# GroupNorm, routed expert 3x3 convolution, BatchNorm, SiLU, residual, sign convolution

A Trainium2 kernel in raw Bass, and a series of changes to it. Each change is traced through the code, then its result is given.

The kernel handles 16 images of 128 channels, with all of `x` resident in `X`, and spreads each image's work over the five queues. The scalar engine computes statistics, normalised images and SiLU, the vector engine mixes expert weights and does the transforms of the tiled convolution, and the tensor engine runs group sums and convolutions into PSUM. Image 0 takes a direct 3x3 convolution, and later images take a six-point transform along the rows. A second group normalisation feeds a sign-weight convolution in two fp16 parts, whose output is added to the stored residual by an accumulating DMA, or, for the last two images, to the residual in `X` by the vector engine. Per-image buffers alternate by parity, and counted semaphores such as `y_ready`, `h_ready`, `logits_ready` and `h_stored` order every hand-over.

## The inputs

The reference program's inputs, by name, type and shape:

~~~text
x: float32 [16, 128, 32, 32]
L0_conv_w_route: float32 [4, 128]
L0_conv_b_route: float32 [4]
L0_conv_w_experts: float32 [4, 128, 128, 3, 3]
L0_conv_bn_gamma: float32 [128]
L0_conv_bn_beta: float32 [128]
L0_conv_bn_mean: float32 [128]
L0_conv_bn_var: float32 [128]
L1_conv_W: float32 [128, 128, 3, 3]
~~~

## The kernel

This version passes the check below.

~~~python
from contextlib import ExitStack
import numpy as np
import concourse.bass as bass
from concourse import mybir
F32 = mybir.dt.float32
F16 = mybir.dt.float16
I32 = mybir.dt.int32
ALU = mybir.AluOpType
ACT = mybir.ActivationFunctionType
B, C, H, W = 16, 128, 32, 32
E, K = 4, 3
HW = H * W
GSIZE = 4
PH = H + 2
KCO = K * C
BANK = 512
GN_EPS = 1e-5
BN_EPS = 1e-5
ACT_SCALE = 256.0
ROOT_HW = 32.0
TILES, TROWS = H // 4, 4
POINTS = 6
M1, M2, P1, P2, P0, PINF = range(POINTS)
INVERSE_SCALE = -1.0 / 6.0
K_ZERO, K_INF = -1.5, -6.0
G0, G2, G1 = 0, 1, 2
KX_ORDER = (1, 0, 2)
TAP_ORDER = (4, 3, 5, 1, 0, 2, 7, 6, 8)
MID, IN = 0, 1
LAG = 3
CHAINS = B + LAG
LATE = 2
WARM = (9, 8)
P_GAMMA, P_BETA, P_MEAN, P_VAR, P_WROUTE, P_BROUTE, P_COLS = 0, 1, 2, 3, 4, 8, 12
def build(nc, x, w_experts, w_sign, params, out):
    x_v = x.rearrange("b c h w -> b c (h w)")
    out_v = out.rearrange("b c h w -> b c (h w)")
    we_v = w_experts.rearrange("p k e x o -> p k e (x o)")
    x_halves = x.rearrange("b c (s h) w -> b s c (h w)", s=2)
    ws_v = w_sign.rearrange("p y x o -> p (y x o)")
    with ExitStack() as ctx:
        def sb(name, shape, dt=F32):
            return ctx.enter_context(nc.sbuf_tensor(name, shape, dt))
        def psum(name, shape):
            return ctx.enter_context(nc.psum_tensor(name, shape, F32))
        def sem(name):
            return ctx.enter_context(nc.semaphore(name))
        X = sb("X", [C, B * HW])
        we = sb("we", [C, E, K, KCO])
        U = [sb(f"U{p}", [C, K, KCO]) for p in range(2)]
        UM = [sb(f"UM{p}", [C, 4, KCO]) for p in range(2)]
        even = sb("even", [C, 2, KCO])
        xn = [sb(f"xn{p}", [C, PH, W]) for p in range(2)]
        e_rows = sb("e_rows", [C, TILES, TROWS, W])
        f_rows = sb("f_rows", [C, TILES, 2, W])
        V = [sb(f"V{p}", [C, TILES, POINTS, W]) for p in range(2)]
        minus = sb("minus", [C, BANK])
        sums = sb("sums", [C, TILES, 2, W])
        diffs = sb("diffs", [C, TILES, 2, W])
        outer = sb("outer", [C, TILES, 2, W])
        y = [sb(f"y{p}", [C, TILES, TROWS, W]) for p in range(2)]
        hn = sb("hn", [C, HW])
        hi = [sb(f"hi{p}", [C, H, W], F16) for p in range(2)]
        lo = [sb(f"lo{p}", [C, H, W], F16) for p in range(2)]
        ev = [sb(f"ev{p}", [C, HW]) for p in range(2)]
        ws_raw = sb("ws_raw", [C, K * KCO])
        ws = sb("ws", [C, K * KCO], F16)
        prm = sb("prm", [C, P_COLS])
        ones = sb("ones", [C, C])
        gdist = sb("gdist", [C, C], I32)
        gge = sb("gge", [C, C])
        gmat = sb("gmat", [C, C])
        gmat_hw = sb("gmat_hw", [C, C])
        nhalf = sb("nhalf", [C, 2])
        bn_ve = sb("bn_ve", [C, 1])
        bn_rs = sb("bn_rs", [C, 1])
        bn_full = sb("bn_full", [C, 1])
        bn_mscale = sb("bn_mscale", [C, 1])
        bn_shift = sb("bn_shift", [C, 1])
        bn_direct = sb("bn_direct", [C, 1])
        bn_tiles = sb("bn_tiles", [C, 1])
        bshare = sb("bshare", [C, E])
        wroute = sb("wroute", [C, E])
        halves = sb("halves", [C, 2, 6])
        agg = {i: sb(f"agg{i}", [C, 2]) for i in (0, B - 1)}
        junk = {n: sb(f"junk_{n}", [C, HW]) for n in ("mean", "var", "mid")}
        warm_out = sb("warm_out", [C, 1])
        nm = sb("nm", [C, CHAINS, 2])
        var = sb("var", [C, CHAINS, 2])
        dev2 = sb("dev2", [C, CHAINS, 2])
        ve = sb("ve", [C, CHAINS, 2])
        rstd = sb("rstd", [C, CHAINS, 2])
        nbias = sb("nbias", [C, CHAINS, 2])
        ysum = sb("ysum", [C, B])
        zr = sb("zr", [C, B])
        pooled = sb("pooled", [C, B, E])
        th = sb("th", [C, B, E])
        route = sb("route", [C, B, E])
        pb = psum("pb", [C, TILES, 2, W])
        pa = psum("pa", [C, TILES, 2, W])
        pe_ = psum("pe_", [C, TILES, 2, W])
        pc = psum("pc", [C, 2, BANK])
        pd = psum("pd", [C, 2, BANK])
        ps = psum("ps", [C, BANK])
        gnm = ps[:, 0:2 * CHAINS].rearrange("p (c k) -> p c k", k=2)
        gvar = ps[:, 64:64 + 2 * CHAINS].rearrange("p (c k) -> p c k", k=2)
        logits = ps[:, 128:128 + E * B].rearrange("p (i e) -> p i e", e=E)
        x_half_loaded = sem("x_half_loaded")
        x_loaded = [sem(f"x_loaded{i}") for i in range(B)]
        we_loaded = [sem(f"we_loaded{g}") for g in range(K)]
        ws_loaded = sem("ws_loaded")
        prm_loaded = sem("prm_loaded")
        zeroed = sem("zeroed")
        gdist_ready = sem("gdist_ready")
        gge_ready = sem("gge_ready")
        gmat_ready = sem("gmat_ready")
        bn_ve_ready = sem("bn_ve_ready")
        bn_rs_ready = sem("bn_rs_ready")
        bn_ready = sem("bn_ready")
        route_prm_ready = sem("route_prm_ready")
        ws_ready = sem("ws_ready")
        halves_ready = sem("halves_ready")
        agg_ready = sem("agg_ready")
        nm_in_ready = sem("nm_in_ready")
        nm_mid_ready = sem("nm_mid_ready")
        var_in_ready = sem("var_in_ready")
        var_mid_ready = sem("var_mid_ready")
        gnm_ready = sem("gnm_ready")
        dev2_ready = sem("dev2_ready")
        gvar_ready = sem("gvar_ready")
        ve_ready = sem("ve_ready")
        rstd_ready = sem("rstd_ready")
        nbias_ready = sem("nbias_ready")
        zr_ready = sem("zr_ready")
        pooled_ready = sem("pooled_ready")
        logits_ready = sem("logits_ready")
        th_ready = sem("th_ready")
        route_ready = sem("route_ready")
        xn_ready = sem("xn_ready")
        mix_first = sem("mix_first")
        mixed = sem("mixed")
        even_ready = sem("even_ready")
        kernel_ready = sem("kernel_ready")
        e_ready = sem("e_ready")
        f_ready = sem("f_ready")
        v_ready = sem("v_ready")
        direct_ready = sem("direct_ready")
        m_ready = sem("m_ready")
        minus_ready = sem("minus_ready")
        sums_ready = sem("sums_ready")
        outer_ready = sem("outer_ready")
        y_ready = sem("y_ready")
        silu_ready = sem("silu_ready")
        added = [sem("added0"), sem("added1")]
        h_ready = sem("h_ready")
        hi_ready = sem("hi_ready")
        hn_ready = sem("hn_ready")
        lo_ready = sem("lo_ready")
        conv_ready = sem("conv_ready")
        evacuated = sem("evacuated")
        h_stored = [sem("h_stored0"), sem("h_stored1")]
        out_added = [sem("out_added0"), sem("out_added1")]
        out_ready = sem("out_ready")
        stored = sem("stored")
        ND = 1
        DVE_RESIDUAL = (0, B - 2, B - 1)
        def img(i):
            return X[:, i * HW:(i + 1) * HW]
        def flat(ap):
            return ap.rearrange("p a b -> p (a b)")
        def flat3(ap):
            return ap.rearrange("p t k w -> p (t k w)")
        def wait(eng, s, n):
            if n > 0:
                eng.wait_ge(s, n)
        def rank(t):
            return max(t - ND, 0)
        def mixes_before(t):
            return K * (E - 1) * min(t, ND) + (E - 1) * rank(t)
        def firsts_before(t):
            return K * min(t, ND) + rank(t)
        def direct_bank(i):
            return (pc, pd)[i + 2 - ND]
        def cols(c):
            return (IN if c < LAG else MID), (2 if c < B else 1)
        def dma_added_before(i):
            return sum(1 for j in range(i % 2, i, 2) if j not in DVE_RESIDUAL)
        def h_before(i):
            return sum(1 for j in DVE_RESIDUAL if j < i)
        def wait_h(eng, i):
            if i == B - 1:
                eng.wait_ge(h_ready, h_before(i) + 2)
            elif i in DVE_RESIDUAL:
                eng.wait_ge(h_ready, h_before(i) + 1)
            else:
                eng.wait_ge(added[i % 2], 16 * (dma_added_before(i) + 1))
        def silus(i):
            return i + 1 + (i == B - 1)
        def dev2s(c):
            return sum(cols(k)[1] - cols(k)[0] for k in range(c + 1))
        def out_parts(i):
            if i == B - 1:
                return ((BANK, BANK + BANK // 2), (0, BANK), (BANK + BANK // 2, HW))
            return ((0, BANK), (BANK, HW))
        def conv_psum(first, last):
            bank = first // BANK
            if last - first < BANK and last == HW:
                return flat3(pb[:])[:, 0:last - first]
            return pc[:, bank, first - bank * BANK:last - bank * BANK]
        def reach(k, first, last, size):
            return max(first, 1 - k), min(last, size + 1 - k)
        block = ctx.enter_context(nc.Block())
        @block.sync
        def _(sp):
            def load(i):
                sp.dma_start(img(i), x_v[i, :, :]).then_inc(x_loaded[i], 16)
            def load_row(slot, row):
                sp.dma_start(we[:, :, slot, :], we_v[:, row, :, :]).then_inc(we_loaded[slot], 16)
            sp.dma_start(img(0)[:, 0:BANK], x_halves[0, 0, :, :]).then_inc(x_half_loaded, 16)
            sp.dma_start(img(0)[:, BANK:HW], x_halves[0, 1, :, :]).then_inc(x_loaded[0], 16)
            sp.dma_start(prm[:], params).then_inc(prm_loaded, 16)
            load_row(G1, 1)
            load(1)
            load_row(G0, 0)
            load_row(G2, 2)
            load(2)
            load(3)
            sp.dma_start(ws_raw[:], ws_v).then_inc(ws_loaded, 16)
            for i in range(4, B):
                sp.wait_ge(x_loaded[i - 3], 16)
                load(i)
            for i in range(B - LATE):
                wait_h(sp, i)
                sp.dma_start(out_v[i, :, :], img(i)).then_inc(h_stored[i % 2], 16)
            done = 0
            for i in range(B - LATE, B):
                for first, last in out_parts(i):
                    done += 1
                    sp.wait_ge(out_ready, done)
                    sp.dma_start(out_v[i, :, first:last], img(i)[:, first:last]).then_inc(stored, 16)
            sp.wait_ge(stored, 16 * done)
            for p in range(2):
                sp.wait_ge(out_added[p], 16 * (B - LATE) // 2)
        @block.gpsimd
        def _(pool):
            g = nc.gpsimd
            def power(c):
                a, b = cols(c)
                pool.wait_ge(ve_ready, c + 1)
                g.tensor_tensor(rstd[:, c, a:b], ve[:, c, a:b], nhalf[:, a:b], ALU.pow).then_inc(rstd_ready, 1)
            def residual(i):
                pool.wait_ge(silu_ready, silus(i))
                g.dma_start(img(i), flat3(y[i % 2][:]), accum_op=ALU.add).then_inc(added[i % 2], 16)
            def add_output(i):
                pool.wait_ge(h_stored[i % 2], 16 * (i // 2 + 1))
                pool.wait_ge(evacuated, i + 1)
                g.dma_start(out_v[i, :, :], ev[i % 2][:], accum_op=ALU.add).then_inc(out_added[i % 2], 16)
            g.memset(nhalf[:], -0.5).then_inc(zeroed, 1)
            g.memset(ones[:], 1.0).then_inc(zeroed, 1)
            g.iota(gdist[:], [[GSIZE, C // GSIZE], [0, GSIZE]], base=0, channel_multiplier=-1) \
             .then_inc(gdist_ready, 1)
            for p in range(2):
                g.memset(xn[p][:, 0:PH:PH - 1, :], 0.0).then_inc(zeroed, 1)
            pool.wait_ge(zeroed, 1)
            pool.wait_ge(bn_ve_ready, 1)
            g.tensor_tensor(bn_rs[:], bn_ve[:], nhalf[:, 0:1], ALU.pow).then_inc(bn_rs_ready, 1)
            for c in range(LAG):
                power(c)
            for t in range(ND):
                if t not in DVE_RESIDUAL:
                    residual(t)
            for t in range(1, B + 1):
                power(t + LAG - 1)
                if 0 <= t - 2 < B - LATE:
                    add_output(t - 2)
                if ND <= t < B and t not in DVE_RESIDUAL:
                    residual(t)
        @block.tensor
        def _(pe):
            mm_ = nc.tensor.matmul
            def warm(products):
                for n in range(products):
                    mm_(pd[:, 0, 0:C], ones[:], ones[:], start=True, stop=True)
            def group_means(c):
                a, b = cols(c)
                if b > IN:
                    pe.wait_ge(nm_in_ready, c + 1)
                if a == MID:
                    pe.wait_ge(nm_mid_ready, c - LAG + 1)
                wait(pe, nbias_ready, c)
                wait(pe, zr_ready, min(c, B))
                wait(pe, th_ready, min(c, B))
                mm_(gnm[:, c, a:b], gmat[:], nm[:, c, a:b], start=True, stop=True).then_inc(gnm_ready, 1)
            def group_vars(c):
                a, b = cols(c)
                if b > IN:
                    pe.wait_ge(var_in_ready, c + 1)
                if a == MID:
                    pe.wait_ge(var_mid_ready, c - LAG + 1)
                pe.wait_ge(dev2_ready, dev2s(c))
                mm_(gvar[:, c, a:b], gmat[:], var[:, c, a:b], start=True, stop=False)
                mm_(gvar[:, c, a:b], gmat_hw[:], dev2[:, c, a:b], start=False, stop=True).then_inc(gvar_ready, 1)
            def route_logits(i):
                pe.wait_ge(pooled_ready, i + 1)
                mm_(logits[:, i, :], ones[:], pooled[:, i, :], start=True, stop=True).then_inc(logits_ready, 1)
            def direct_part(i, n, half):
                slot, ky = ((G1, 1), (G0, 0), (G2, 2))[n]
                pe.wait_ge(xn_ready, i + 1)
                pe.wait_ge(mixed, mixes_before(i) + (E - 1) * (n + 1))
                r0, r1 = reach(ky, half * (H // 2), (half + 1) * (H // 2), H)
                rows = direct_bank(i)[:, half, :].rearrange("p (h w) -> p h w", w=W)
                for kx in KX_ORDER:
                    c0, c1 = reach(kx, 0, W, W)
                    mm = mm_(rows[:, r0 - half * (H // 2):r1 - half * (H // 2), c0:c1],
                             U[i % 2][:, slot, kx * C:(kx + 1) * C],
                             xn[i % 2][:, r0 + ky:r1 + ky, c0 + kx - 1:c1 + kx - 1],
                             start=(n == 0 and kx == KX_ORDER[0]), stop=(n == K - 1 and kx == KX_ORDER[-1]))
                if n == K - 1:
                    mm.then_inc(direct_ready, 1)
            def point(t, bank, j, k, weights):
                for n, kx in enumerate(KX_ORDER):
                    c0, c1 = reach(kx, 0, W, W)
                    mm = mm_(bank[:, :, j, c0:c1], weights[:, kx * C:(kx + 1) * C],
                             V[t % 2][:, :, k, c0 + kx - 1:c1 + kx - 1], start=(n == 0), stop=(n == K - 1))
                return mm
            def minus_points(t):
                r = rank(t)
                pe.wait_ge(v_ready, 5 * r + 2)
                wait(pe, minus_ready, r)
                for j, k in enumerate((M1, M2)):
                    pe.wait_ge(kernel_ready, 4 * r + k + 1)
                    mm = point(t, pb, j, k, UM[t % 2][:, k, :])
                mm.then_inc(m_ready, 1)
            def plus_points(t):
                r = rank(t)
                pe.wait_ge(v_ready, 5 * r + 4)
                wait(pe, sums_ready, 2 * r)
                for j, k in enumerate((P1, P2)):
                    pe.wait_ge(kernel_ready, 4 * r + k + 1)
                    mm = point(t, pa, j, k, UM[t % 2][:, k, :])
                mm.then_inc(m_ready, 1)
            def end_points(t):
                r = rank(t)
                pe.wait_ge(v_ready, 5 * r + 5)
                wait(pe, y_ready, 4 * r)
                for j, (k, slot) in enumerate(((P0, G0), (PINF, G2))):
                    mm = point(t, pe_, j, k, U[t % 2][:, slot, :])
                mm.then_inc(m_ready, 1)
            def product(i, part, tap, first, last):
                ky, kx = tap // K, tap % K
                r0, r1 = reach(ky, first // W, last // W, H)
                c0, c1 = reach(kx, 0, W, W)
                rows = conv_psum(first, last).rearrange("p (h w) -> p h w", w=W)
                mm = mm_(rows[:, r0 - first // W:r1 - first // W, c0:c1], ws[:, tap * C:(tap + 1) * C],
                         (hi, lo)[part][i % 2][:, r0 + ky - 1:r1 + ky - 1, c0 + kx - 1:c1 + kx - 1],
                         start=(part == 0 and tap == TAP_ORDER[0]), stop=(part == 1 and tap == TAP_ORDER[-1]))
                if part == 1 and tap == TAP_ORDER[-1]:
                    mm.then_inc(conv_ready, 1)
            def sign_half(i, part, half):
                if half == 0:
                    pe.wait_ge((hi_ready, lo_ready)[part], i + 1)
                    if part == 0:
                        wait(pe, evacuated, min(i, B - LATE))
                for tap in TAP_ORDER:
                    product(i, part, tap, half * BANK, (half + 1) * BANK)
            def sign_conv_last():
                i = B - 1
                one, two, three = out_parts(i)
                for part, (first, last) in ((0, two), (0, one), (1, one), (1, two), (0, three), (1, three)):
                    if part == 0 and (first, last) == two:
                        pe.wait_ge(hi_ready, B)
                        pe.wait_ge(out_ready, 1)
                    if part == 0 and (first, last) == one:
                        pe.wait_ge(hi_ready, B + 1)
                        pe.wait_ge(out_ready, 2)
                    if part == 1 and (first, last) == one:
                        pe.wait_ge(lo_ready, B)
                    if part == 0 and (first, last) == three:
                        pe.wait_ge(sums_ready, 2 * (B - ND))
                    for tap in TAP_ORDER:
                        product(i, part, tap, first, last)
            pe.wait_ge(zeroed, 2)
            pe.wait_ge(prm_loaded, 16)
            warm(WARM[0])
            pe.wait_ge(gmat_ready, 2)
            group_means(0)
            group_vars(0)
            route_logits(0)
            warm(WARM[1])
            direct_part(0, 0, 0)
            group_means(1)
            direct_part(0, 0, 1)
            group_vars(1)
            direct_part(0, 1, 0)
            route_logits(1)
            direct_part(0, 1, 1)
            group_means(2)
            direct_part(0, 2, 0)
            group_vars(2)
            direct_part(0, 2, 1)
            route_logits(2)
            for t in range(1, B + 1):
                if t < B:
                    minus_points(t)
                    if t == 1:
                        group_means(t + LAG - 1)
                    else:
                        group_vars(t + LAG - 1)
                    plus_points(t)
                    if t == 1:
                        group_vars(t + LAG - 1)
                    end_points(t)
                    if t + LAG - 1 < B:
                        route_logits(t + LAG - 1)
                if t == 1:
                    pe.wait_ge(ws_ready, 1)
                if t == B:
                    sign_conv_last()
                else:
                    sign_half(t - 1, 0, 0)
                    sign_half(t - 1, 0, 1)
                    if t == B - 1:
                        group_means(t + LAG)
                    sign_half(t - 1, 1, 0)
                    if t < B - 1:
                        group_means(t + LAG)
                    else:
                        group_vars(t + LAG)
                    sign_half(t - 1, 1, 1)
        @block.scalar
        def _(act):
            activation = nc.scalar.activation
            def mean_in(i):
                act.wait_ge(x_loaded[i], 16)
                wait(act, nm_in_ready, i)
                activation(junk["mean"][:], img(i), ACT.Identity, scale=-1.0 / (HW * ROOT_HW),
                           accum_out=nm[:, i, IN:IN + 1]).then_inc(nm_in_ready, 1)
            def var_in(i):
                act.wait_ge(nm_in_ready, i + 1)
                wait(act, var_in_ready, i)
                activation(junk["var"][:], img(i), ACT.Square, bias=nm[:, i, IN:IN + 1], scale=1.0 / ROOT_HW,
                           accum_out=var[:, i, IN:IN + 1]).then_inc(var_in_ready, 1)
            def mean_mid(i):
                c = i + LAG
                act.wait_ge(silu_ready, silus(i))
                activation(nm[:, c, MID:MID + 1], ysum[:, i:i + 1], ACT.Identity, bias=nm[:, i, IN:IN + 1],
                           scale=-1.0 / (HW * ROOT_HW)).then_inc(nm_mid_ready, 1)
            def var_mid(i):
                c = i + LAG
                wait_h(act, i)
                act.wait_ge(nm_mid_ready, i + 1)
                wait(act, var_mid_ready, i)
                activation(junk["mid"][:], img(i), ACT.Square, bias=nm[:, c, MID:MID + 1], scale=1.0 / ROOT_HW,
                           accum_out=var[:, c, MID:MID + 1]).then_inc(var_mid_ready, 1)
            def deviations(c):
                a, b = cols(c)
                act.wait_ge(gnm_ready, c + 1)
                for k in range(a, b):
                    activation(dev2[:, c, k:k + 1], gnm[:, c, k:k + 1], ACT.Square, bias=nm[:, c, k:k + 1],
                               scale=-1.0).then_inc(dev2_ready, 1)
            def normalise(i):
                act.wait_ge(nbias_ready, i + 1)
                if i - 2 >= ND:
                    act.wait_ge(v_ready, 5 * (rank(i - 2) + 1))
                elif i - 2 >= 0:
                    act.wait_ge(direct_ready, 2 * (i - 1))
                activation(xn[i % 2][:, 1:1 + H, :], img(i).rearrange("p (h w) -> p h w", h=H), ACT.Identity,
                           bias=nbias[:, i, IN:IN + 1], scale=rstd[:, i, IN:IN + 1]).then_inc(xn_ready, 1)
            def routing(i):
                act.wait_ge(logits_ready, i + 1)
                activation(th[:, i, :], logits[:, i, :], ACT.Tanh, scale=0.5).then_inc(th_ready, 1)
                act.wait_ge(th_ready, i + 1)
                activation(route[:, i, :], th[:, i, :], ACT.Copy, bias=0.5, scale=0.5).then_inc(route_ready, 1)
            def mix(i):
                act.wait_ge(route_ready, i + 1)
                if i < ND:
                    for g in (G1, G0, G2):
                        act.wait_ge(we_loaded[g], 16)
                        activation(U[i % 2][:, g, :], we[:, 0, g, :], ACT.Copy,
                                   scale=route[:, i, 0:1]).then_inc(mix_first, 1)
                    return
                if i - 2 >= ND:
                    act.wait_ge(m_ready, 3 * (rank(i - 2) + 1))
                elif i - 2 >= 0:
                    act.wait_ge(direct_ready, 2 * (i - 1))
                for g in range(K):
                    act.wait_ge(we_loaded[g], 16)
                activation(flat(U[i % 2][:]), flat(we[:, 0, :, :]), ACT.Copy,
                           scale=route[:, i, 0:1]).then_inc(mix_first, 1)
            def sign_weights():
                act.wait_ge(ws_loaded, 16)
                activation(ws[:], ws_raw[:], ACT.Sign).then_inc(ws_ready, 1)
            def copy_minus(t):
                r = rank(t)
                act.wait_ge(m_ready, 3 * r + 1)
                wait(act, sums_ready, 2 * r)
                activation(minus[:], flat3(pb[:]), ACT.Copy).then_inc(minus_ready, 1)
            def silu(i):
                if i == 0:
                    act.wait_ge(bn_ready, 5)
                if i < ND:
                    act.wait_ge(direct_ready, 2 * (i + 1))
                    activation(flat3(y[i % 2][:]), flat(direct_bank(i)[:]), ACT.Silu, bias=bn_shift[:, 0:1],
                               scale=bn_direct[:, 0:1], accum_out=ysum[:, i:i + 1]).then_inc(silu_ready, 1)
                elif i < B - 1:
                    act.wait_ge(y_ready, 4 * (rank(i) + 1))
                    activation(flat3(y[i % 2][:]), flat3(y[i % 2][:]), ACT.Silu, bias=bn_shift[:, 0:1],
                               scale=bn_tiles[:, 0:1], accum_out=ysum[:, i:i + 1]).then_inc(silu_ready, 1)
                else:
                    for half in range(2):
                        act.wait_ge(y_ready, 4 * rank(i) + 4 + 2 * half)
                        part = flat3(y[i % 2][:, half * (TILES // 2):(half + 1) * (TILES // 2), :, :])
                        activation(part, part, ACT.Silu, bias=bn_shift[:, 0:1], scale=bn_tiles[:, 0:1]) \
                            .then_inc(silu_ready, 1)
            def split_hi(i):
                c = i + LAG
                act.wait_ge(nbias_ready, c + 1)
                if i >= 2:
                    act.wait_ge(conv_ready, 2 * (i - 1))
                for first, last in ((0, H // 2 + 1), (H // 2 + 1, H)) if i == B - 1 else ((0, H),):
                    activation(hi[i % 2][:, first:last, :], img(i).rearrange("p (h w) -> p h w", h=H)[:, first:last, :],
                               ACT.Identity, bias=nbias[:, c, MID:MID + 1], scale=rstd[:, c, MID:MID + 1]) \
                        .then_inc(hi_ready, 1)
            def split_hn(i):
                c = i + LAG
                wait(act, lo_ready, i)
                activation(hn[:], img(i), ACT.Identity, bias=nbias[:, c, MID:MID + 1],
                           scale=rstd[:, c, MID:MID + 1]).then_inc(hn_ready, 1)
            def evacuate(i):
                act.wait_ge(conv_ready, 2 * (i + 1))
                if i >= 2:
                    act.wait_ge(out_added[i % 2], 16 * (i // 2))
                activation(ev[i % 2][:], flat(pc[:]), ACT.Copy, scale=1.0 / ACT_SCALE).then_inc(evacuated, 1)
            act.wait_ge(zeroed, 1)
            activation(warm_out[:], nhalf[:, 0:1], ACT.Silu)
            act.wait_ge(zeroed, 4)
            act.wait_ge(nm_in_ready, 1)
            deviations(0)
            normalise(0)
            routing(0)
            mix(0)
            mean_in(1)
            var_in(1)
            deviations(1)
            mean_in(2)
            normalise(1)
            routing(1)
            mix(1)
            var_in(2)
            deviations(2)
            mean_in(3)
            normalise(2)
            sign_weights()
            silu(0)
            mean_mid(0)
            routing(2)
            mix(2)
            var_mid(0)
            var_in(3)
            for t in range(1, B):
                if t > 1:
                    var_mid(t - 1)
                    deviations(t + LAG - 1)
                copy_minus(t)
                if t == 1:
                    deviations(t + LAG - 1)
                if t >= 2:
                    evacuate(t - 2)
                split_hi(t - 1)
                split_hn(t - 1)
                if t + 2 < B:
                    normalise(t + 2)
                    routing(t + 2)
                silu(t)
                if t < B - 1:
                    mean_mid(t)
                if t + 2 < B:
                    mix(t + 2)
                if t + LAG < B:
                    mean_in(t + LAG)
                    var_in(t + LAG)
            deviations(CHAINS - 1)
            split_hi(B - 1)
            split_hn(B - 1)
        @block.vector
        def _(dve):
            v = nc.vector
            def group_matrix():
                dve.wait_ge(gdist_ready, 1)
                v.tensor_scalar(gge[:], gdist[:], -float(GSIZE - 1), 1.0 / GSIZE, ALU.is_ge, ALU.mult) \
                 .then_inc(gge_ready, 1)
                dve.wait_ge(gge_ready, 1)
                v.scalar_tensor_tensor(out=gmat[:], in0=gdist[:], scalar=0.0, in1=gge[:], op0=ALU.is_le,
                                       op1=ALU.mult).then_inc(gmat_ready, 1)
                dve.wait_ge(gmat_ready, 1)
                v.tensor_scalar(gmat_hw[:], gmat[:], float(HW), None, ALU.mult).then_inc(gmat_ready, 1)
            def parameters():
                dve.wait_ge(prm_loaded, 16)
                v.tensor_scalar(bn_ve[:], prm[:, P_VAR:P_VAR + 1], BN_EPS, None, ALU.add).then_inc(bn_ve_ready, 1)
                v.tensor_scalar(bshare[:], prm[:, P_BROUTE:P_BROUTE + E], 1.0 / C, None, ALU.mult) \
                 .then_inc(route_prm_ready, 1)
                v.tensor_scalar(wroute[:], prm[:, P_WROUTE:P_WROUTE + E], ROOT_HW / ACT_SCALE, None, ALU.mult) \
                 .then_inc(route_prm_ready, 1)
            def batch_norm():
                dve.wait_ge(bn_rs_ready, 1)
                v.tensor_tensor(bn_full[:], bn_rs[:], prm[:, P_GAMMA:P_GAMMA + 1], ALU.mult).then_inc(bn_ready, 1)
                dve.wait_ge(bn_ready, 1)
                v.tensor_tensor(bn_mscale[:], bn_full[:], prm[:, P_MEAN:P_MEAN + 1], ALU.mult).then_inc(bn_ready, 1)
                v.tensor_scalar(bn_direct[:], bn_full[:], 1.0 / ACT_SCALE, None, ALU.mult).then_inc(bn_ready, 1)
                v.tensor_scalar(bn_tiles[:], bn_full[:], INVERSE_SCALE / ACT_SCALE, None, ALU.mult) \
                 .then_inc(bn_ready, 1)
                dve.wait_ge(bn_ready, 2)
                v.tensor_tensor(bn_shift[:], prm[:, P_BETA:P_BETA + 1], bn_mscale[:], ALU.subtract) \
                 .then_inc(bn_ready, 1)
            def half_stats(i, half):
                v.bn_stats(halves[:, half, :], img(i)[:, half * BANK:(half + 1) * BANK]).then_inc(halves_ready, 1)
            def aggregate(i, c, k, nm_ready, var_ready):
                n = 1 if i == 0 else 2
                dve.wait_ge(halves_ready, 2 * n)
                v.bn_aggr(agg[i][:], halves[:]).then_inc(agg_ready, 1)
                dve.wait_ge(agg_ready, n)
                v.tensor_scalar(nm[:, c, k:k + 1], agg[i][:, 0:1], -1.0 / ROOT_HW, None, ALU.mult) \
                 .then_inc(nm_ready, 1)
                v.tensor_scalar(var[:, c, k:k + 1], agg[i][:, 1:2], 1.0, None, ALU.mult).then_inc(var_ready, 1)
            def variance(c):
                a, b = cols(c)
                dve.wait_ge(gvar_ready, c + 1)
                v.tensor_scalar(ve[:, c, a:b], gvar[:, c, a:b], 1.0 / ACT_SCALE ** 2, GN_EPS / ACT_SCALE ** 2,
                                ALU.mult, ALU.add).then_inc(ve_ready, 1)
            def biases(c):
                a, b = cols(c)
                dve.wait_ge(rstd_ready, c + 1)
                v.scalar_tensor_tensor(out=nbias[:, c, a:b], in0=gnm[:, c, a:b], scalar=ROOT_HW,
                                       in1=rstd[:, c, a:b], op0=ALU.mult, op1=ALU.mult).then_inc(nbias_ready, 1)
                if c < B:
                    v.scalar_tensor_tensor(out=zr[:, c:c + 1], in0=gnm[:, c, IN:IN + 1], scalar=nm[:, c, IN:IN + 1],
                                           in1=rstd[:, c, IN:IN + 1], op0=ALU.subtract, op1=ALU.mult) \
                     .then_inc(zr_ready, 1)
            def pool_routes(c):
                if c < B:
                    dve.wait_ge(zr_ready, c + 1)
                    v.scalar_tensor_tensor(out=pooled[:, c, :], in0=wroute[:], scalar=zr[:, c:c + 1], in1=bshare[:],
                                           op0=ALU.mult, op1=ALU.add).then_inc(pooled_ready, 1)
            def mix_row(i, n):
                g = (G1, G0, G2)[n]
                dve.wait_ge(mix_first, K * i + n + 1)
                for e in range(1, E):
                    if e > 1:
                        dve.wait_ge(mixed, mixes_before(i) + (E - 1) * n + e - 1)
                    v.scalar_tensor_tensor(out=U[i % 2][:, g, :], in0=we[:, e, g, :], scalar=route[:, i, e:e + 1],
                                           in1=U[i % 2][:, g, :], op0=ALU.mult, op1=ALU.add).then_inc(mixed, 1)
            def mix(i, e):
                if i < ND or i >= B:
                    return
                if e == 1:
                    dve.wait_ge(mix_first, firsts_before(i) + 1)
                else:
                    dve.wait_ge(mixed, mixes_before(i) + e - 1)
                v.scalar_tensor_tensor(out=flat(U[i % 2][:]), in0=flat(we[:, e, :, :]), scalar=route[:, i, e:e + 1],
                                       in1=flat(U[i % 2][:]), op0=ALU.mult, op1=ALU.add).then_inc(mixed, 1)
            def even_rows(i):
                if i < ND or i >= B:
                    return
                u = U[i % 2]
                dve.wait_ge(mixed, mixes_before(i + 1))
                v.tensor_tensor(even[:, 0, :], u[:, G0, :], u[:, G2, :], ALU.add).then_inc(even_ready, 1)
                v.scalar_tensor_tensor(out=even[:, 1, :], in0=u[:, G2, :], scalar=4.0, in1=u[:, G0, :],
                                       op0=ALU.mult, op1=ALU.add).then_inc(even_ready, 1)
            def kernel_rows(i, sign):
                if i < ND or i >= B:
                    return
                u, um, r = U[i % 2], UM[i % 2], rank(i)
                first = M1 if sign < 0 else P1
                dve.wait_ge(even_ready, 2 * r + 1)
                v.tensor_tensor(um[:, first, :], even[:, 0, :], u[:, G1, :], ALU.subtract if sign < 0 else ALU.add) \
                 .then_inc(kernel_ready, 1)
                dve.wait_ge(even_ready, 2 * r + 2)
                v.scalar_tensor_tensor(out=um[:, first + 1, :], in0=u[:, G1, :], scalar=2.0 * sign,
                                       in1=even[:, 1, :], op0=ALU.mult, op1=ALU.add).then_inc(kernel_ready, 1)
            def transform_sums(i):
                if i < ND or i >= B:
                    return
                rows = lambda first: xn[i % 2][:, first:first + H, :].rearrange("p (t k) w -> p t (k w)", k=TROWS)
                dve.wait_ge(xn_ready, i + 1)
                v.scalar_tensor_tensor(out=flat3(e_rows[:]), in0=flat(xn[i % 2][:, 0:H, :]), scalar=-4.0,
                                       in1=flat(xn[i % 2][:, 2:2 + H, :]), op0=ALU.mult, op1=ALU.add) \
                 .then_inc(e_ready, 1)
                v.tensor_tensor(f_rows[:].rearrange("p t k w -> p t (k w)"), rows(2)[:, :, W:3 * W],
                                rows(0)[:, :, W:3 * W], ALU.subtract).then_inc(f_ready, 1)
            def transform(i):
                if i < ND or i >= B:
                    return
                r, vi = rank(i), V[i % 2]
                dve.wait_ge(e_ready, r + 1)
                v.tensor_tensor(vi[:, :, M1, :], e_rows[:, :, 2, :], e_rows[:, :, 1, :], ALU.subtract) \
                 .then_inc(v_ready, 1)
                dve.wait_ge(f_ready, r + 1)
                v.scalar_tensor_tensor(out=vi[:, :, M2, :], in0=f_rows[:, :, 0, :], scalar=-2.0,
                                       in1=f_rows[:, :, 1, :], op0=ALU.mult, op1=ALU.add).then_inc(v_ready, 1)
                v.tensor_tensor(vi[:, :, P1, :], e_rows[:, :, 2, :], e_rows[:, :, 1, :], ALU.add) \
                 .then_inc(v_ready, 1)
                v.scalar_tensor_tensor(out=vi[:, :, P2, :], in0=f_rows[:, :, 0, :], scalar=2.0,
                                       in1=f_rows[:, :, 1, :], op0=ALU.mult, op1=ALU.add).then_inc(v_ready, 1)
                er = e_rows[:].rearrange("p t k w -> p t (k w)")
                v.tensor_tensor(vi[:].rearrange("p t k w -> p t (k w)")[:, :, P0 * W:(PINF + 1) * W],
                                er[:, :, 2 * W:4 * W], er[:, :, 0:2 * W], ALU.subtract).then_inc(v_ready, 1)
            def inverse_inner(t):
                r, yt = rank(t), y[t % 2]
                dve.wait_ge(minus_ready, r + 1)
                dve.wait_ge(m_ready, 3 * r + 2)
                v.tensor_tensor(flat3(sums[:]), flat3(pa[:]), minus[:], ALU.add).then_inc(sums_ready, 1)
                v.tensor_tensor(flat3(diffs[:]), flat3(pa[:]), minus[:], ALU.subtract).then_inc(sums_ready, 1)
                dve.wait_ge(sums_ready, 2 * r + 1)
                v.scalar_tensor_tensor(out=outer[:, :, 0, :], in0=sums[:, :, 1, :], scalar=-0.25, in1=sums[:, :, 0, :],
                                       op0=ALU.mult, op1=ALU.add).then_inc(outer_ready, 1)
                dve.wait_ge(sums_ready, 2 * r + 2)
                v.scalar_tensor_tensor(out=outer[:, :, 1, :], in0=diffs[:, :, 1, :], scalar=-2.0,
                                       in1=diffs[:, :, 0, :], op0=ALU.mult, op1=ALU.add).then_inc(outer_ready, 1)
                if t >= 2:
                    if t - 2 in DVE_RESIDUAL:
                        dve.wait_ge(h_ready, h_before(t - 2) + 1)
                    else:
                        dve.wait_ge(added[t % 2], 16 * (dma_added_before(t - 2) + 1))
                v.scalar_tensor_tensor(out=yt[:, :, 1, :], in0=diffs[:, :, 1, :], scalar=-0.5, in1=diffs[:, :, 0, :],
                                       op0=ALU.mult, op1=ALU.add).then_inc(y_ready, 1)
                v.tensor_tensor(yt[:, :, 2, :], sums[:, :, 0, :], sums[:, :, 1, :], ALU.subtract).then_inc(y_ready, 1)
            def inverse_outer(t):
                r, yt = rank(t), y[t % 2]
                dve.wait_ge(outer_ready, 2 * r + 2)
                dve.wait_ge(m_ready, 3 * r + 3)
                for a, b in ((0, TILES // 2), (TILES // 2, TILES)) if t == B - 1 else ((0, TILES),):
                    for k, row, scale in ((0, 0, K_ZERO), (1, 3, K_INF)):
                        v.scalar_tensor_tensor(out=yt[:, a:b, row, :], in0=pe_[:, a:b, k, :], scalar=scale,
                                               in1=outer[:, a:b, k, :], op0=ALU.mult, op1=ALU.add) \
                         .then_inc(y_ready, 1)
            def residual(i):
                dve.wait_ge(silu_ready, silus(i))
                v.tensor_tensor(img(i), flat3(y[i % 2][:]), img(i), ALU.add).then_inc(h_ready, 1)
            def residual_last():
                i = B - 1
                for half in range(2):
                    dve.wait_ge(silu_ready, i + 1 + half)
                    part = img(i)[:, half * BANK:(half + 1) * BANK]
                    rows = flat3(y[i % 2][:, half * (TILES // 2):(half + 1) * (TILES // 2), :, :])
                    v.tensor_tensor(part, rows, part, ALU.add).then_inc(h_ready, 1)
                for half in range(2):
                    dve.wait_ge(h_ready, h_before(i) + half + 1)
                    half_stats(i, half)
                aggregate(i, CHAINS - 1, MID, nm_mid_ready, var_mid_ready)
            def low_part(i):
                dve.wait_ge(hn_ready, i + 1)
                dve.wait_ge(hi_ready, i + 1 + (i == B - 1))
                if i >= 2:
                    dve.wait_ge(conv_ready, 2 * (i - 1))
                v.tensor_tensor(flat(lo[i % 2][:]), hn[:], flat(hi[i % 2][:]), ALU.subtract).then_inc(lo_ready, 1)
            def output_part(i, n):
                first, last = out_parts(i)[n]
                dve.wait_ge(conv_ready, 2 * i + 1 + n)
                part = img(i)[:, first:last]
                v.scalar_tensor_tensor(out=part, in0=conv_psum(first, last), scalar=1.0 / ACT_SCALE, in1=part,
                                       op0=ALU.mult, op1=ALU.add).then_inc(out_ready, 1)
            group_matrix()
            dve.wait_ge(x_half_loaded, 16)
            half_stats(0, 0)
            dve.wait_ge(x_loaded[0], 16)
            half_stats(0, 1)
            aggregate(0, 0, IN, nm_in_ready, var_in_ready)
            parameters()
            variance(0)
            dve.wait_ge(route_prm_ready, 2)
            biases(0)
            pool_routes(0)
            batch_norm()
            mix_row(0, 0)
            mix_row(0, 1)
            variance(1)
            mix_row(0, 2)
            biases(1)
            pool_routes(1)
            transform_sums(1)
            transform(1)
            mix(1, 1)
            mix(1, 2)
            variance(2)
            mix(1, 3)
            even_rows(1)
            biases(2)
            kernel_rows(1, -1)
            pool_routes(2)
            kernel_rows(1, 1)
            residual(0)
            transform_sums(2)
            transform(2)
            mix(2, 1)
            for t in range(1, B + 1):
                c = t + LAG - 1
                if t > 1:
                    mix(t + 1, 1)
                mix(t + 1, 2)
                mix(t + 1, 3)
                even_rows(t + 1)
                if t == 1:
                    kernel_rows(t + 1, -1)
                    kernel_rows(t + 1, 1)
                    inverse_inner(t)
                    variance(c)
                    inverse_outer(t)
                    biases(c)
                    pool_routes(c)
                elif t < B - 1:
                    variance(c)
                    kernel_rows(t + 1, -1)
                    biases(c)
                    pool_routes(c)
                    kernel_rows(t + 1, 1)
                    inverse_inner(t)
                    inverse_outer(t)
                elif t == B - 1:
                    variance(c)
                    biases(c)
                    inverse_inner(t)
                    inverse_outer(t)
                if t < B:
                    low_part(t - 1)
                transform_sums(t + 2)
                if t in DVE_RESIDUAL and ND <= t < B - 1:
                    residual(t)
                transform(t + 2)
                if t == B - 1:
                    residual_last()
                    variance(CHAINS - 1)
                    biases(CHAINS - 1)
                    output_part(B - 2, 0)
                    output_part(B - 2, 1)
                    low_part(B - 1)
                    for n in range(len(out_parts(B - 1))):
                        output_part(B - 1, n)
def kernel(x, L0_conv_w_route, L0_conv_b_route, L0_conv_w_experts, L0_conv_bn_gamma, L0_conv_bn_beta,
           L0_conv_bn_mean, L0_conv_bn_var, L1_conv_W):
    import concourse.bacc as bacc
    from concourse.bass_utils import run_bass_kernel_spmd
    lay = np.ascontiguousarray
    bn = [np.asarray(a)[:, None] for a in (L0_conv_bn_gamma, L0_conv_bn_beta, L0_conv_bn_mean, L0_conv_bn_var)]
    params = bn + [np.asarray(L0_conv_w_route).T, np.broadcast_to(np.asarray(L0_conv_b_route)[None, :], (C, E))]
    arrays = {
        "x": lay(x),
        "w_experts": lay(np.transpose(np.asarray(L0_conv_w_experts), (2, 3, 0, 4, 1))),
        "w_sign": lay(np.transpose(np.asarray(L1_conv_W), (1, 2, 3, 0))),
        "params": lay(np.concatenate(params, axis=1)),
    }
    nc = bacc.Bacc("TRN2", target_bir_lowering=False, num_devices=1)
    args = [nc.dram_tensor(n, a.shape, mybir.dt.from_np(a.dtype), kind="ExternalInput").ap() for n, a in arrays.items()]
    out = nc.dram_tensor("out", (B, C, H, W), F32, kind="ExternalOutput").ap()
    build(nc, *args, out)
    r = run_bass_kernel_spmd(nc, [arrays], core_ids=[0])
    return r.results[0]["out"]
~~~

## The check

Each version is built for the chip and then run in the instruction-level simulator with its race detector on. The run must end, and the outputs must be finite and agree with the reference within bounds. A version can fail by a data race (a PSUM bank conflict among them), a semaphore race, a deadlock, NaN or inf, wrong values, a read of memory that it has not written, or a refusal by the build. The simulator fills memory that was never written with NaN and refuses most reads of bytes that still belong to an earlier tile.

## Change 1, to the kernel above

This one passes the check and is taken as given; a later change starts from it.

~~~diff
--- before.py
+++ after.py
@@ -158,7 +158,7 @@
         lo_ready = sem("lo_ready")
         conv_ready = sem("conv_ready")
         evacuated = sem("evacuated")
-        h_stored = [sem("h_stored0"), sem("h_stored1")]
+        h_stored = [sem(f"h_stored{i}") for i in range(B - LATE)]
         out_added = [sem("out_added0"), sem("out_added1")]
         out_ready = sem("out_ready")
         stored = sem("stored")
@@ -231,7 +231,7 @@
                 load(i)
             for i in range(B - LATE):
                 wait_h(sp, i)
-                sp.dma_start(out_v[i, :, :], img(i)).then_inc(h_stored[i % 2], 16)
+                sp.dma_start(out_v[i, :, :], img(i)).then_inc(h_stored[i], 16)
             done = 0
             for i in range(B - LATE, B):
                 for first, last in out_parts(i):
@@ -252,7 +252,7 @@
                 pool.wait_ge(silu_ready, silus(i))
                 g.dma_start(img(i), flat3(y[i % 2][:]), accum_op=ALU.add).then_inc(added[i % 2], 16)
             def add_output(i):
-                pool.wait_ge(h_stored[i % 2], 16 * (i // 2 + 1))
+                pool.wait_ge(h_stored[i], 16)
                 pool.wait_ge(evacuated, i + 1)
                 g.dma_start(out_v[i, :, :], ev[i % 2][:], accum_op=ALU.add).then_inc(out_added[i % 2], 16)
             g.memset(nhalf[:], -0.5).then_inc(zeroed, 1)
~~~

## Change 2, on top of change 1

~~~diff
--- before.py
+++ after.py
@@ -163,7 +163,7 @@
         out_ready = sem("out_ready")
         stored = sem("stored")
         ND = 1
-        DVE_RESIDUAL = (0, B - 2, B - 1)
+        DVE_RESIDUAL = tuple(range(B))
         def img(i):
             return X[:, i * HW:(i + 1) * HW]
         def flat(ap):
~~~

The change puts every image in `DVE_RESIDUAL`, so the vector engine makes all residual additions and no accumulating DMA makes them. Two things are to be checked: whether each `residual(t)` in the vector queue can get its `silu_ready` count without a circular wait, and whether each wait on `h_stored` identifies one finished store now that stores follow `h_ready` alone.

Vector iteration `t` issues `inverse_outer(t)`, `low_part(t - 1)` and `transform_sums(t + 2)`, then `residual(t)`, which waits for `silu_ready` `t + 1`. `silu(t)` needs `y_ready` 4t, complete with `inverse_outer(t)`. Ahead of it in the scalar queue, `var_mid(t - 1)` needs `h_ready` t from `residual(t - 1)`, `evacuate(t - 2)` needs a convolution fed by `low_part(t - 2)`, `split_hi(t - 1)` needs `biases(t + 2)`, `normalise(t + 2)` needs `transform(t)`, and `routing(t + 2)` needs `pool_routes(t + 2)`. Every one of these vector calls is queued before `residual(t)`, so no circle closes. `inverse_inner(t)` waits for `h_ready` t - 1, given by `residual(t - 2)`.

`h_before(i)` is now `i`, and `residual(0)` to `residual(14)` raise `h_ready` in that order, so `wait_h(sp, i)` waits for `i + 1`, the increment of `residual(i)`. The store then adds 16 to `h_stored[i]`, which nothing else increments. A store of image `i + 2` that starts early counts on a different semaphore, so `pool.wait_ge(h_stored[i], 16)` is met by store `i` alone.

Verdict: it passes the check.

Result: the version passed the check.

## Change 3, to the kernel above

~~~diff
--- before.py
+++ after.py
@@ -163,7 +163,7 @@
         out_ready = sem("out_ready")
         stored = sem("stored")
         ND = 1
-        DVE_RESIDUAL = (0, B - 2, B - 1)
+        DVE_RESIDUAL = tuple(range(B))
         def img(i):
             return X[:, i * HW:(i + 1) * HW]
         def flat(ap):
~~~

The change puts every image in `DVE_RESIDUAL`, so residual additions leave the gpsimd DMA queue for the vector engine. Two things are to be checked: whether the store of image `i` is known complete before the store of image `i + 2` increments the same `h_stored[i % 2]`, and whether the `h_ready` counts used by `wait_h` and `inverse_inner` match the order of the vector engine's residuals.

`wait_h(sp, 2)` now takes the branch `eng.wait_ge(h_ready, h_before(i) + 1)`, so the store of image 2 waits for `h_ready` 3 from the vector engine's `residual(2)`. That store raises `h_stored[0]` from 16 to 32. `add_output(0)` waits for 16 on the same entry, in Pool iteration `t = 2` behind `power(4)`. Vector iteration 2 needs only `rstd_ready` 5 from Pool, in `biases(4)`, and `power(4)` gives it before Pool reaches that wait. `evacuate(0)` has no `out_added` wait, and Pool's own `residual(2)`, queued behind `add_output(0)`, is no longer issued.

Nothing orders store 2 after Pool's wait. The Trainium skill, "DMA: Bandwidth & Descriptors", states that with two DMAs in flight on one semaphore the later one's early increments can fill the count. `add_output(0)` can then accumulate onto bytes that store 0 has yet to overwrite.

`h_before(i)` equals `i`, and residuals run in image order, so `wait_h` at `i + 1` and `inverse_inner(t)` at `t - 1` match. The shared `h_stored` entry decides.

Verdict: it fails with a semaphore race.

Result: the version failed with a semaphore race.

~~~text
SemaphoreRace: SP (I-91) increments semaphore 171:h_stored0 from 16 to 32 and is not ordered after Pool (I-148)'s wait for it >= 16, which can be met by SP (I-87) (incremented it to 16) and also by this update: on hardware the wait may pass after either.
~~~

## Change 4, to the kernel above

~~~diff
--- before.py
+++ after.py
@@ -549,10 +549,11 @@
             var_in(2)
             deviations(2)
             mean_in(3)
-            normalise(2)
+            var_in(3)
             sign_weights()
             silu(0)
             mean_mid(0)
+            normalise(2)
             routing(2)
             mix(2)
             var_mid(0)
~~~

The change puts a `var_in(3)` call before `sign_weights()`, keeps the one after `var_mid(0)`, and moves `normalise(2)` below `mean_mid(0)`. Two things are to be checked: whether `silu(0)` can finish without `xn_ready` having reached 3, and whether `var[:, 3, IN:IN + 1]` and the count of `var_in_ready` are final when `group_vars` relies on them.

`silu(0)` waits for `bn_ready` 5, from `batch_norm()`, and `direct_ready` 2, from `direct_part(0, 2, half)`, which needs `xn_ready` 1 and `mixed` 9. `xn_ready` 3 is awaited only by `transform_sums(2)`, behind `residual(0)` in the vector queue. `normalise(2)` needs `nbias_ready` 3 from `biases(2)`, queued before `residual(0)`, and `direct_ready` 2. `silu(0)` and `mean_mid(0)` finish without it.

Both `var_in(3)` calls compute `var[:, 3, IN:IN + 1]` from `img(3)` and `nm[:, 3, IN:IN + 1]`. `img(3)` is first altered by `residual(3)`, after `silu(3)`, so both write one value. `var_in_ready` is 4 after the first and 5 after the second, and one ahead from there.

`group_vars(c)` also waits for `dev2s(c)`, fed by `deviations(c)`. The Trainium skill, "PSUM — Partial Sum Buffer", calls ScalarE's queue strict FIFO. `deviations(3)` stands behind both calls and `copy_minus(1)`; for `c` from 4 to 15, `var_in(c)` is issued in iteration `c - 3` and `deviations(c)` in `c - 2`. Each value is final when read.

Verdict: it passes the check.

Result: the version passed the check.
